# A change to a kernel

A Trainium2 kernel in raw Bass. Each change is traced through the code before it is run; then its result is given, and at the end why.

## The inputs

The reference program's inputs, by name, type and shape:

~~~text
x: float32 [2, 1024, 256]
cond_1024: float32 [2, 256]
L0_cond_router_w: float32 [8, 256]
L0_cond_router_t_w: float32 [8, 256]
L0_cond_router_bias: float32 [8]
L0_cond_sw1: float32 [512, 256]
L0_cond_sw3: float32 [512, 256]
L0_cond_sw2: float32 [256, 512]
L0_cond_rw1: float32 [8, 128, 256]
L0_cond_rw2: float32 [8, 256, 128]
L0_attn_inproj_f: float32 [256, 1024]
L0_attn_conv_w_f: float32 [512, 4]
L0_attn_conv_b_f: float32 [512]
L0_attn_xproj_f: float32 [512, 48]
L0_attn_dt_w_f: float32 [16, 512]
L0_attn_dt_b_f: float32 [512]
L0_attn_Alog_f: float32 [512, 16]
L0_attn_Dp_f: float32 [512]
L0_attn_outproj_f: float32 [512, 256]
L0_attn_inproj_b: float32 [256, 1024]
L0_attn_conv_w_b: float32 [512, 4]
L0_attn_conv_b_b: float32 [512]
L0_attn_xproj_b: float32 [512, 48]
L0_attn_dt_w_b: float32 [16, 512]
L0_attn_dt_b_b: float32 [512]
L0_attn_Alog_b: float32 [512, 16]
L0_attn_Dp_b: float32 [512]
L0_attn_outproj_b: float32 [512, 256]
L0_attn_gate_w: float32 [512, 256]
L0_attn_gate_b: float32 [256]
L0_attn_proj_w: float32 [256, 256]
L0_attn_proj_b: float32 [256]
L0_ffn_phi: float32 [256, 64, 32]
L0_ffn_W: float32 [64, 256, 256]
L0_ffn_b: float32 [64, 256]
~~~

## The kernel

This version passes the check below. Parts that the changes do not touch are left out, as marked.

~~~python
import itertools
from contextlib import ExitStack
import numpy as np
import concourse.bass as bass
from concourse import mybir
F32 = mybir.dt.float32
F32R = mybir.dt.float32r
ALU = mybir.AluOpType
ACT = mybir.ActivationFunctionType
AX_X = mybir.AxisListType.X
P = 128
BATCH, SEQ, DM = 2, 1024, 256
TOKENS = BATCH * SEQ
CT = 512
KC = DM // P
# ... lines 16 to 21 stand in the diff
    return mm
def wait(eng, semaphore, value):
    if isinstance(value, int) and value <= 0:
        return
    eng.wait_ge(semaphore, value)
def moe_phase(nc, a, cond, ahead):
    with ExitStack() as ctx:
        def sb(name, shape, dtype=F32):
            return ctx.enter_context(nc.sbuf_tensor("moe_" + name, shape, dtype))
        def ps(name, shape):
            return ctx.enter_context(nc.psum_tensor("moe_" + name, shape, F32))
        def sem(name):
            return ctx.enter_context(nc.semaphore("moe_" + name))
        NT = TOKENS // P
        CB, NC = SEQ // CT, TOKENS // CT
        TPB = SEQ // P
        HB = 4
        xT = sb("xT", [P, KC, TOKENS])
        sw1, sw3 = sb("sw1", [P, KC, SHARED]), sb("sw3", [P, KC, SHARED])
        sw2 = sb("sw2", [P, SU, DM])
        rw1, rw2 = sb("rw1", [P, KC, EXPERTS * P]), sb("rw2", [P, EXPERTS, DM])
        x_s = [sb(f"x_s{i}", [P, KC, TOKENS], F32R) for i in range(2)]
        w1_s = [sb(f"w1_s{i}", [P, KC, UNITS * P], F32R) for i in range(2)]
# ... lines 45 to 51 stand in the diff
                  (sw2[:], w2_s, (slice(0, SU), slice(None)))]
        SPLITS += [(rw1[:, k, :], w1_s, (k, slice(SHARED, UNITS * P))) for k in range(KC)]
        SPLITS += [(rw2[:, e:e + SU, :], w2_s, (slice(SU + e, 2 * SU + e), slice(None))) for e in range(0, EXPERTS, SU)]
        SPLITS += [(xT[:, :, c * CT:(c + 1) * CT], x_s, (slice(None), slice(c * CT, (c + 1) * CT))) for c in range(1, NC)]
        X0, SW1, SW3, SW2, RW1, RW2, X1 = 1, 2, 3, 4, 6, 8, 9
# ... lines 57 to 95 stand in the diff
                  for flat in (sw3[:].rearrange("p k c -> p (k c)"), sw2[:].rearrange("p u c -> p (u c)"),
                               rw2_flat[:, 0:KC * CT], rw2_flat[:, KC * CT:2 * KC * CT])]
        raw_in, fold_done = sem("raw_in"), sem("fold_done")
        block = ctx.enter_context(nc.Block())
        @block.sync
        def _(sp):
            def load_raw(d):
                wait(sp, fold_done, len(pieces) * d)
                sp.dma_start(raw[:], a["inwu"][d]).then_inc(raw_in, 16)
                sp.dma_start(rw1[:].rearrange("p k c -> p (k c)"), a["convw"][d].partition_broadcast(P)).then_inc(raw_in, 16)
            def store_folded(d):
                sp.wait_ge(fold_done, len(pieces) * (d + 1))
# ... lines 108 to 127 stand in the diff
                if c == 2:
                    for cc in range(KC):
                        sp.wait_ge(stored[0][cc], 2 * 16)
                    ahead.load_tokens(sp, cond, 0)
                for cc in range(KC):
                    sp.wait_ge(second_read, KC * c + cc + 1)
                    sp.dma_start(cond[2 * b, :, cc, h * CT:(h + 1) * CT], out_sb[:, cc, :]
                                 ).then_inc(stored[0][cc], 16)
                    sp.wait_ge(turned_back, KC * c + cc + 1)
                    sp.dma_start(cond[2 * b + 1, :, cc, (CB - 1 - h) * CT:(CB - h) * CT], rev_sb[:, cc, :]
                                 ).then_inc(stored[1][cc], 16)
                if c < 2:
                    store_folded(c)
                if c == 0:
                    load_raw(1)
            for slot in stored[0] + stored[1]:
                sp.wait_ge(slot, 16 * NC)
# ... lines 145 to 194 stand in the diff
                            wait(pe, second_read, KC * c)
                        mm = split_products(nc, second[:, cc, :], [w[:, u, cc * P:(cc + 1) * P] for w in w2_s],
                                            [h[:, u % HB, :] for h in hid_s], u == 0, u == UNITS - 1)
                        if u == UNITS - 1:
                            mm.then_inc(second_done, 1)
# ... lines 200 to 212 stand in the diff
            def high(s):
                if s == 0:
                    act.wait_ge(loaded_x[0], 16)
                elif s < X1 - 1:
                    act.wait_ge(loaded_w[(0, 1, 2, 3, 3, 4, 4)[s - 1]], 16)
# ... lines 218 to 229 stand in the diff
                    act.wait_ge(hid_used, (UNITS - 1) * c + u - HB + 1)
                else:
                    wait(act, second_done, KC * c)
                nc.scalar.activation(hid_s[0][:, u % HB, :], hid[:, u % 2, :], ACT.Copy).then_inc(hid_high, 1)
            def chunk(c, first_chunk=False):
                for u in range(UNITS):
                    act.wait_ge(first_done, 2 * (UNITS * c + u) + 1)
# ... lines 237 to 244 stand in the diff
                for cc in range(KC):
                    act.wait_ge(second_done, KC * c + cc + 1)
                    wait(act, stored[0][cc], 16 * c)
                    wait(act, turned_back, KC * (c - 1) + cc + 1)
                    nc.scalar.activation(out_sb[:, cc, :], second[:, cc, :], ACT.Copy,
                                         scale=1.0 / (1 + TOP_K)).then_inc(second_read, 1)
            chunk(0, first_chunk=True)
            with act.Fori(1, NC) as c:
                chunk(c)
# ... lines 254 to 259 stand in the diff
            for d in range(2):
                pool.wait_ge(raw_in, 2 * 16 * (d + 1))
                wait(pool, ahead.folded, len(pieces) * 16 * d)
                for i, piece in enumerate(pieces):
                    half, c = divmod(i, KC)
                    own = slice(half * DC // 2, (half + 1) * DC // 2)
                    columns = raw[:, c, :].rearrange("p (d c) -> p d c", d=DC)[:, own].unsqueeze(2)
                    nc.gpsimd.tensor_tensor(piece, columns.to_broadcast([P, DC // 2, TAPS, P]), taps_wide[:, own], ALU.mult
                                            ).then_inc(fold_done, 1)
        @block.vector
        def _(dve):
            links = [0]
            def link(ins):
# ... lines 273 to 335 stand in the diff
DC = DIN // P
GROUPS = 2 * BATCH
HALVES = SEQ // CT
D32 = 32
NG, NJ, NI = P // D32, NST * D32 // P, P // D32
PERIODS = GROUPS * DC
UPP = NJ * NI
UNITS_ALL = PERIODS * UPP
# ... lines 344 to 359 left out
def pe_chores(k, p, r):
    n = k + 1
    more, done = n < GROUPS, k > 0
    if r == 0:
        step = [("t", k, p + 1)] if p + 1 < DC else [("t", n, 0)] if more else []
# ... lines 365 to 393 left out
class GateLoads:
    def __init__(self, nc, ctx):
        self.weights = ctx.enter_context(nc.sbuf_tensor("gate_weights", [P, 2 * KC, DM], F32))
        self.bias = ctx.enter_context(nc.sbuf_tensor("gate_bias", [P, KC], F32))
        self.loaded = ctx.enter_context(nc.semaphore("gate_loaded"))
    def load(self, sp, a):
        for dst, name in ((self.weights, "gatew"), (self.bias, "gateb")):
            sp.dma_start(dst[:], a[name]).then_inc(self.loaded, 16)
class FirstLoads:
    def __init__(self, nc, ctx, fold):
        def sb(name, shape):
            return ctx.enter_context(nc.sbuf_tensor("scan_" + name, shape, F32))
# ... lines 406 to 418 left out
    def load_vectors(self, sp, a):
        for dst, name in ((self.vec, "vecs"), (self.neg_a, "alog"), (self.one_row, "one_row"), (self.xw, "xw"), (self.dtw, "dtw"),
                          (self.taps, "taps")):
            sp.dma_start(dst[:], a[name]).then_inc(self.vecs, 16)
# ... lines 423 to 431 left out
def mamba_phase(nc, a, cond, bc_rows, dd_rows, y_all, ahead):
    with ExitStack() as ctx:
        def sb(name, shape):
            return ctx.enter_context(nc.sbuf_tensor("scan_" + name, shape, F32))
        def ps(name, shape):
            return ctx.enter_context(nc.psum_tensor("scan_" + name, shape, F32))
        def sem(name):
            return ctx.enter_context(nc.semaphore("scan_" + name))
# ... lines 440 to 444 left out
        ident, sel = sb("ident", [P, P]), sb("sel", [P, D32])
# ... lines 446 to 487 left out
        def step_add(engine, eng, w):
            eng.wait_ge(soft, (HALVES + 2) * (w + 1))
            freed(eng, *(("t", *divmod(w, DC), h) for h in range(HALVES)))
            engine.tensor_tensor(dd[:, 0, :], dd[:, 0, :], dd[:, 1, :], ALU.add).then_inc(delta_done, 1)
        def step_du(engine, eng, w):
# ... lines 493 to 495 left out
            engine.tensor_tensor(dd[:, 1, :], dd[:, 0, :], uc[:, k % 2, dc, :], ALU.mult).then_inc(du_done, 1)
# ... lines 497 to 501 left out
        def _(sp):
# ... lines 503 to 505 left out
            def load_rows(k, j):
# ... lines 507 to 511 left out
                for i in range(2):
                    src = bc_rows[k][i * NST + NG * j:i * NST + NG * (j + 1), :]
                    sp.dma_start(bc[:, j, i, :], src.unsqueeze(0).to_broadcast([D32, NG, SEQ])).then_inc(bc_in[j], 16)
# ... lines 515 to 518 left out
            def load_rep(w, i):
# ... lines 520 to 526 left out
                src = dd_rows[w % 2][i * D32:(i + 1) * D32].rearrange("d k t -> d (k t)")
                sp.dma_start(rep[:, e % REPS].rearrange("p k t -> p (k t)"),
                             src.unsqueeze(1).to_broadcast([D32, NG, 2 * SEQ])).then_inc(rep_in[e % REPS], 16)
# ... lines 530 to 540 left out
            for dst, name in ((ident, "ident"), (sel, "sel")):
                sp.dma_start(dst[:], a[name]).then_inc(consts_in, 16)
# ... lines 543 to 591 left out
        def _(pe):
# ... lines 593 to 612 left out
            def first_in_proj(dc, h):
                out, done = claim(("u", 0, dc, h))
# ... lines 615 to 617 left out
                mm.then_inc(done, 1)
# ... lines 619 to 627 left out
            def x_proj(k, h):
                out, done = claim(("x", k, h))
# ... lines 630 to 633 left out
                mm.then_inc(done, 1)
            def step_size(k, dc, h):
                out, done = claim(("t", k, dc, h))
                freed(pe, *(("x", k, i) for i in range(HALVES)))
                nc.tensor.matmul(out, dtw[:, k % 2, dc * P:(dc + 1) * P], dbl[0:DTR + 1, h * CT:(h + 1) * CT],
                                 start=True, stop=True).then_inc(done, 1)
            def z_gate(k, dc, h):
                out, done = claim(("z", k, dc, h))
# ... lines 642 to 646 left out
                mm.then_inc(done, 1)
            def out_proj(k, cc, h):
                out, done = claim(("o", k, cc, h))
# ... lines 650 to 654 left out
                mm.then_inc(done, 1)
# ... lines 656 to 697 left out
        def _(act):
# ... lines 699 to 707 left out
            def first_conv(dc, h):
                x, free = ready(act, "u", 0, dc, h)
                nc.scalar.activation(u0[:, dc, TAPS - 1 + h * CT:TAPS - 1 + (h + 1) * CT], x, ACT.Copy).then_inc(u0_done, 1)
                nc.scalar.activation(uc[:, 0, dc, h * CT:(h + 1) * CT], x, ACT.Identity, scale=taps[:, dc, TAPS - 1:TAPS],
                                     bias=vec[:, 0, 0, dc:dc + 1]).then_inc(free, 1)
# ... lines 713 to 902 left out
NEXP, SLOTS = 64, 32
NP = NEXP * SLOTS
NCH = NP // CT
MT = SEQ // P
# ... lines 907 to 909 left out
def mix_phase(nc, a, y_all, x1_rows, x1_stored, kept, gates):
    xt_s, xm_s = kept["xt_s"], kept["xm_s"]
    with ExitStack() as ctx:
        def sb(name, shape):
            return ctx.enter_context(nc.sbuf_tensor("mix_" + name, shape, F32))
        def ps(name, shape):
            return ctx.enter_context(nc.psum_tensor("mix_" + name, shape, F32))
        def sem(name):
            return ctx.enter_context(nc.semaphore("mix_" + name))
        NC, CB = TOKENS // CT, SEQ // CT
        gw, gb, loaded_w = gates.weights, gates.bias, gates.loaded
# ... lines 921 to 931 left out
        whole = sb("whole", [P, 2, CT])
# ... lines 933 to 937 left out
        loaded_x = [sem(f"loaded_x{b}") for b in range(BATCH)]
# ... lines 939 to 941 left out
        turned, turn_high, low_done = (sem(n) for n in ("turned", "turn_high", "low_done"))
# ... lines 943 to 993 left out
        def _(pe):
# ... lines 995 to 1004 left out
            def project(c):
                pe.wait_ge(y_done, KC * (c + 1))
                for cc in range(KC):
                    if c >= 1:
                        pe.wait_ge(res_done, KC * (c - 1) + cc + 1)
                    for k in range(KC):
                        mm = nc.tensor.matmul(pp[:, cc, :], pw[:, k, cc * P:(cc + 1) * P], y[:, c % 2, k, :],
                                              start=(k == 0), stop=(k == KC - 1))
                    mm.then_inc(proj_mm, 1)
            def turn(g):
# ... lines 1015 to 1021 left out
                for q in range(4):
                    cc, m = q % 2, 2 * j + q // 2
                    src = x1[:, cc, b * SEQ:(b + 1) * SEQ] if kind == 0 else xm_t[:, cc, b, :]
                    mm = nc.tensor.transpose(tr[:, g % 2, q * P:(q + 1) * P], src[:, m * P:(m + 1) * P], kept["ident"][:])
# ... lines 1026 to 1041 left out
        def _(act):
# ... lines 1043 to 1060 left out
            def turned_out(g):
# ... lines 1062 to 1067 left out
                else:
                    high = nc.scalar.activation(xm_s[0][:, b, 2 * j:2 * j + 2, :],
# ... lines 1070 to 1129 left out
        def _(dve):
            links = [2]
            def link(ins):
                links[0] += 1
                ins.then_inc(chain, 1)
                dve.wait_ge(chain, links[0])
# ... lines 1136 to 1146 left out
            def threshold(b, ccs):
                def each(step):
                    for cc in ccs:
                        step(cc, stat[:, KC * b + cc, :]).then_inc(chain, 1)
# ... lines 1151 to 1192 left out
            for j in range(TG):
# ... lines 1194 to 1198 left out
                nc.vector.tensor_tensor(xm_s[1][tile], tr[:, g % 2, :].rearrange("p (m d) -> p m d", m=2),
                                        xm_s[0][tile].bitcast(F32), ALU.subtract).then_inc(turn_read[g % 2], 1)
# ... lines 1201 to 1205 left out
def ffn_phase(nc, a, x1_rows, kept, out):
    xt_s, xm_s, half_sum, phi, phi_s, ident = (kept[n] for n in ("xt_s", "xm_s", "half_sum", "phi", "phi_s", "ident"))
    loaded_phi, phi_split = kept["loaded_phi"], kept["phi_split"]
    with ExitStack() as ctx:
        def sb(name, shape, dtype=F32):
            return ctx.enter_context(nc.sbuf_tensor("ffn_" + name, shape, dtype))
        def ps(name, shape):
            return ctx.enter_context(nc.psum_tensor("ffn_" + name, shape, F32))
        def sem(name):
            return ctx.enter_context(nc.semaphore("ffn_" + name))
# ... lines 1216 to 1229 left out
        part = sb("part", [P, NCH, MT, BATCH])
        den, rden = sb("den", [P, MT, BATCH]), sb("rden", [P, MT, BATCH])
# ... lines 1232 to 1239 left out
        tanh_done, split_done, exp_done = sem("tanh_done"), sem("split_done"), sem("exp_done")
# ... lines 1241 to 1251 left out
        def _(sp):
# ... lines 1253 to 1256 left out
            def chunk(c, final=False):
                for j in range(JT):
                    sp.wait_ge(y_mm, JT * (c - 1) + j + 1)
                    sp.dma_start(wt[:, j], a["ew"][bass.ds(c * JT + j, 1)].rearrange("o p n k e -> (o p) n k e")
                                 ).then_inc(w_loaded[j], 16)
                sp.wait_ge(y_sb, JT * c)
                sp.dma_start(ebias[:], a["ebias"][:, bass.ds(c * JT, JT), :]).then_inc(loaded_b, 16)
                if not final:
                    sp.wait_ge(phi_split, c + 1)
                    sp.dma_start(phi[:], a["phi"][:, :, bass.ds((c + 1) * CT, CT)]).then_inc(loaded_phi, 16)
# ... lines 1267 to 1284 left out
        def _(pe):
            def logits(c, m):
# ... lines 1287 to 1307 left out
            def gather(c, m, b):
                pe.wait_ge(split_done, 2 * (MT * c + m) + 2)
# ... lines 1310 to 1334 left out
            def experts(c, j, first):
# ... lines 1336 to 1342 left out
                elif j == 1:
                    pe.wait_ge(et_act if first else et_dve, MT * (c + 1))
# ... lines 1345 to 1347 left out
                for b in range(BATCH):
                    for k in range(KC):
                        for n in range(XPT):
                            mm = nc.tensor.matmul(bank[n * SLOTS:(n + 1) * SLOTS, b * DM:(b + 1) * DM],
                                                  slots[:, b, k, j * P + n * SLOTS:j * P + (n + 1) * SLOTS],
                                                  wt[:, j, n, k, :], start=(k == 0), stop=(k == KC - 1),
                                                  tile_position=(0, n * SLOTS))
                mm.then_inc(y_mm, 1)
            def chunk(c, first):
                for m in range(MT):
                    logits(c, m)
                    if not first:
                        combine(c - 1, m)
                    if m >= 1:
                        tile_rest(c, m - 1, first)
                tile_rest(c, MT - 1, first)
                for j in range(JT):
                    experts(c, j, first)
# ... lines 1366 to 1371 left out
        def _(act):
            def turn_out(c, m):
                act.wait_ge(et_turned, 2 * (MT * c + m) + 1)
                wait(act, out_done, MT * (c - 1) + m + 1)
                nc.scalar.activation(et[:, 0, :, m * P:(m + 1) * P], tb[:].rearrange("p (j s) -> p j s", j=JT),
                                     ACT.Copy).then_inc(et_act, 1)
            def chunk(c, final=False):
                for m in range(MT):
                    t = MT * c + m
                    wait(act, diff_done, t - 1)
                    for b in range(BATCH):
                        act.wait_ge(l_done, BATCH * t + b + 1)
                        nc.scalar.activation(lsb[:, m % 2, b, :], lg[:, b, :], ACT.Copy).then_inc(l_copied, 1)
                    act.wait_ge(diff_done, t + 1)
                    nc.scalar.activation(tanh[:], tanh[:], ACT.Tanh, scale=0.5
                                         ).then_inc(tanh_done, 1)
                    if m >= 1:
                        turn_out(c, m - 1)
                    act.wait_ge(nm_ready, t + 1)
                    wait(act, et_turned, 2 * (t - 1))
                    for b in range(BATCH):
                        nc.scalar.activation(ex[:, m % 2, b, :], lsb[:, m % 2, b, :], ACT.Exp,
                                             bias=nmax[:, bass.ds(c + 1, 1), m, b],
                                             accum_out=part[:, bass.ds(c, 1), m, b]).then_inc(exp_done, 1)
                    nc.scalar.activation(alpha[:, bass.ds(c, 1), m, :], drop[:, bass.ds(c, 1), m, :], ACT.Exp
                                         ).then_inc(alpha_done, 1)
                turn_out(c, MT - 1)
                act.wait_ge(slots_step, 2 * MT * (c + 1) - 1)
                wait(act, y_mm, JT * c)
                for cc in range(KC):
                    nc.scalar.activation(slots[:, 0, cc, :], sl[:, 0, cc, :], ACT.Identity, scale=-0.5,
                                         bias=half_sum[:, cc, 0:1]).then_inc(sl_act, 1)
                if not final:
                    act.wait_ge(loaded_phi, 16 * (c + 2))
                    act.wait_ge(l_done, BATCH * MT * (c + 1))
                    nc.scalar.activation(phi_s[0][:], phi[:], ACT.Copy).then_inc(phi_high, 1)
# ... lines 1408 to 1417 left out
        def _(dve):
            links = [0]
            def link(ins):
                links[0] += 1
                ins.then_inc(chain, 1)
                dve.wait_ge(chain, links[0])
# ... lines 1424 to 1429 left out
            def add_output(c, m, last=False):
# ... lines 1431 to 1433 left out
                for b in range(BATCH):
                    step = nc.vector.scalar_tensor_tensor(acc[:, m, b, :], acc[:, m, b, :], alpha[:, bass.ds(c, 1), m, b],
                                                          bank[:, b * DM:(b + 1) * DM], ALU.mult, ALU.add)
                step.then_inc(acc_done, 1)
            def chunk(c, first=False, final=False):
                for m in range(MT):
                    t = MT * c + m
                    dve.wait_ge(l_copied, BATCH * (t + 1))
                    nc.vector.tensor_reduce(lmax[:, m, :], lsb[:, m % 2], AX_X, ALU.max, negate=True).then_inc(small, 1)
# ... lines 1443 to 1447 left out
                    nc.vector.tensor_tensor(drop[:, bass.ds(c, 1), m, :], nmax[:, bass.ds(c + 1, 1), m, :],
                                            nmax[:, bass.ds(c, 1), m, :], ALU.subtract).then_inc(nm_ready, 1)
                    wait(dve, split_done, 2 * t)
# ... lines 1451 to 1456 left out
                    nc.vector.tensor_copy(tanh_s[0][:, m % 2, :], tanh[:]).then_inc(split_done, 1)
                    dve.wait_ge(split_done, 2 * t + 1)
                    nc.vector.tensor_tensor(tanh_s[1][:, m % 2, :], tanh[:], tanh_s[0][:, m % 2, :].bitcast(F32),
                                            ALU.subtract).then_inc(split_done, 1)
# ... lines 1461 to 1489 left out
            for c in range(1, NCH):
                link(nc.vector.tensor_tensor(den[:], den[:], alpha[:, c], ALU.mult))
                link(nc.vector.tensor_tensor(den[:], den[:], part[:, c], ALU.add))
            link(nc.vector.reciprocal(rden[:], den[:]))
            for m in range(MT):
# ... lines 1495 to 1497 left out
                for b in range(BATCH):
                    last = nc.vector.scalar_tensor_tensor(xres[:, m % 2, b, :], acc[:, m, b, :], rden[:, m, b:b + 1],
                                                          xres[:, m % 2, b, :], ALU.mult, ALU.add)
                last.then_inc(res_done, 1)
def ffn_inputs(i):
    g = {k: np.asarray(v) for k, v in i.items()}
    w = g["L0_ffn_W"].reshape(NP // P, XPT, KC, P, DM).transpose(0, 3, 1, 2, 4)
    b = g["L0_ffn_b"].reshape(NP // P, XPT, 1, DM)
    return {
        "phi": rows(g["L0_ffn_phi"].reshape(DM, NP)), "ew": np.ascontiguousarray(w),
        "ebias": np.broadcast_to(b, (NP // P, XPT, SLOTS, DM)).reshape(NP // P, P, DM).transpose(1, 0, 2),
    }
CONST = {
    "ident": np.eye(P, dtype=np.float32),
    "sel": np.repeat(np.eye(D32, dtype=np.float32), P // D32, axis=0),
    "one_row": np.eye(XROWS, dtype=np.float32)[:, DTR:DTR + 1],
    "tri": np.broadcast_to(np.tril(np.ones((EXPERTS, EXPERTS), np.float32), -1)[None], (P, EXPERTS, EXPERTS)),
}
def rows(w, k=P):
    w = np.asarray(w)
# ... lines 1518 to 1526 stand in the diff
        "rw2T": np.ascontiguousarray(g["L0_cond_rw2"].transpose(2, 0, 1)),
    }
def mix_and_ffn(nc, a, y_all, x1_rows, out, gates):
    with ExitStack() as ctx:
        kept = {name: ctx.enter_context(nc.sbuf_tensor(name, shape, F32)) for name, shape in (
            ("ident", [P, P]),
            ("phi", [P, KC, CT]),
            ("half_sum", [P, KC, BATCH]),
        )}
        for name, shape in (("xt_s", [P, KC, BATCH, SEQ]), ("xm_s", [P, BATCH, MT, DM]), ("phi_s", [P, KC, CT])):
            kept[name] = [ctx.enter_context(nc.sbuf_tensor(f"{name}{i}", shape, F32R)) for i in range(2)]
        for name in ("loaded_phi", "phi_split"):
            kept[name] = ctx.enter_context(nc.semaphore(name))
        x1_stored = [ctx.enter_context(nc.semaphore(f"x1_stored{q}")) for q in range(2)]
        mix_phase(nc, a, y_all, x1_rows, x1_stored, kept, gates)
        ffn_phase(nc, a, x1_rows, kept, out)
def build(nc, a, out):
    cond = nc.dram_tensor("cond", [GROUPS, P, KC, SEQ], F32).ap()
    bc_rows = nc.dram_tensor("bc_rows", [GROUPS, 2 * NST, SEQ], F32).ap()
    dd_rows = nc.dram_tensor("dd_rows", [2, P, 2, SEQ], F32).ap()
# ... lines 1547 to 1549 left out
    with ExitStack() as outer:
# ... lines 1551 to 1554 left out
        gates = GateLoads(nc, outer)
# ... lines 1556 to 1567 left out
~~~

## The check

Each version is built for the chip and then run in the instruction-level simulator with its race detector on. The run must end, and the outputs must be finite and agree with the reference within bounds. A version can fail by a data race, a semaphore race, a deadlock, NaN or inf, wrong values, a read of memory that it has not written, or a refusal by the build. The simulator fills memory that was never written with NaN and refuses most reads of bytes that still belong to an earlier tile.

## Change 1, to the kernel above

~~~diff
--- before.py
+++ after.py
@@ -16,6 +16,7 @@
 SHARED, EXPERTS, EXPERT_H, TOP_K = 512, 8, 128, 2
 SU = SHARED // P
 UNITS = SU + EXPERTS
+E32 = 32
 def split_products(nc, out, lhs, rhs, first, last):
     for i, (x, y) in enumerate(((0, 0), (0, 1), (1, 0))):
         mm = nc.tensor.matmul(out, lhs[x], rhs[y], start=first and i == 0, stop=last and i == 2)
@@ -45,7 +46,7 @@
         w3_s = [sb(f"w3_s{i}", [P, KC, SHARED], F32R) for i in range(2)]
         w2_s = [sb(f"w2_s{i}", [P, UNITS, DM], F32R) for i in range(2)]
         hid_s = [sb(f"hid_s{i}", [P, HB, CT], F32R) for i in range(2)]
-        comb_s = [sb(f"comb_s{i}", [P, CT // P, EXPERTS], F32R) for i in range(2)]
+        gates_s = sb("gates_s", [P, 2, CT], F32R)
         ident_s = sb("ident_s", [P, P], F32R)
         SPLITS = [(xT[:, :, 0:CT], x_s, (slice(None), slice(0, CT))),
                   (sw1[:], w1_s, (slice(None), slice(0, SHARED))), (sw3[:], w3_s, (slice(None), slice(None))),
@@ -57,39 +58,42 @@
         def part(s, i):
             _, parts, (rows, cols) = SPLITS[s]
             return parts[i][:, rows, cols]
-        rout = sb("rout", [P, KC, EXPERTS])
-        rout_t = sb("rout_t", [P, KC, EXPERTS])
+        rout = sb("rout", [P, KC, E32])
+        rout_t = sb("rout_t", [P, KC, E32])
         temb = sb("temb", [P, KC, BATCH])
-        temb_wide = sb("temb_wide", [P, KC, BATCH, P])
         bias = sb("bias", [P, EXPERTS])
         ident, tri = sb("ident", [P, P]), sb("tri", [P, EXPERTS, EXPERTS])
-        t_logit = sb("t_logit", [P, BATCH, EXPERTS])
-        prob, score, mask, comb = (sb(n, [P, NT, EXPERTS]) for n in ("prob", "score", "mask", "comb"))
+        t_logit, logit_sb = sb("t_logit", [P, 1]), sb("logit_sb", [P, CT])
+        prob, score, mask = (sb(n, [P, NT, EXPERTS]) for n in ("prob", "score", "mask"))
+        comb_wide = sb("comb_wide", [P, NT, E32])
+        comb = comb_wide[:, :, 0:EXPERTS]
         gt, eq = (sb(n, [P, NT, EXPERTS, EXPERTS]) for n in ("gt", "eq"))
         rank = sb("rank", [P, NT, EXPERTS])
         den, rden, big, half = (sb(n, [P, NT]) for n in ("den", "rden", "big", "half"))
         act_h = sb("act_h", [P, 2, CT])
         hid = sb("hid", [P, 2, CT])
-        out_sb, rev_sb = sb("out_sb", [P, KC, CT]), sb("rev_sb", [P, KC, CT])
+        out_sb, rev_sb = (t[:].rearrange("p t a b -> p (t a b)").rearrange("p (k t) -> p k t", k=KC) for t in (gt, eq))
         scratch = sb("scratch", [P, 8])
         first = ps("first", [P, 3, 2, CT])
         second = ps("second", [P, KC, CT])
-        loaded_router = sem("loaded_router")
+        loaded_router, loaded_ident = sem("loaded_router"), sem("loaded_ident")
         loaded_x = [sem(f"loaded_x{c}") for c in range(NC)]
         loaded_w = [sem(f"loaded_w{n}") for n in ("sw1", "sw3", "sw2", "rw1", "rw2")]
-        high_done, split_done = sem("high_done"), sem("split_done")
+        high_done, split_done, sw1_split = sem("high_done"), sem("split_done"), sem("sw1_split")
         ident_done, hid_high, hid_split = sem("ident_done"), sem("hid_high"), sem("hid_split")
         loaded_tri = sem("loaded_tri")
-        wide_made, logits_done, probs_done = sem("wide_made"), sem("logits_done"), sem("probs_done")
+        logits_done, logits_out, logits_turned, probs_done = (sem(n) for n in (
+            "logits_done", "logits_out", "logits_turned", "probs_done"))
         chain = sem("chain")
-        t_done, summed, comb_ready = sem("t_done"), sem("summed"), sem("comb_ready")
+        t_done, t_copied, padded, comb_ready = sem("t_done"), sem("t_copied"), sem("padded"), sem("comb_ready")
+        gates_turned, gates_ready = sem("gates_turned"), sem("gates_ready")
         first_done, act_done = sem("first_done"), sem("act_done")
         hid_done, hid_used = sem("hid_done"), sem("hid_used")
         second_done, second_read = sem("second_done"), sem("second_read")
         turned_back = sem("turned_back")
         stored = [[sem(f"stored{d}_{cc}") for cc in range(KC)] for d in range(2)]
-        logits = first[:, 2, 1, 0:NT * EXPERTS].rearrange("p (t e) -> p t e", e=EXPERTS)
-        t_part = first[:, 1, 1, 0:BATCH * EXPERTS].rearrange("p (b e) -> p b e", e=EXPERTS)
+        by_expert, by_token = second[:, 0, :], second[:, 1, :]
+        t_part, turned = first[:, 2, 1, 0:1], first[:, 1, 1, :]
         raw, taps_wide = sw1, rw1[:].rearrange("p k (d t c) -> p (k d) t c", d=DC // KC, t=TAPS)
         rw2_flat = rw2[:].rearrange("p e c -> p (e c)")
         pieces = [flat.rearrange("p (d t c) -> p d t c", d=DC // KC, t=TAPS)
@@ -108,20 +112,30 @@
                 for i, piece in enumerate(pieces):
                     half, c = divmod(i, KC)
                     sp.dma_start(ahead.fold[d][:, half * DC // 2:(half + 1) * DC // 2, c], piece).then_inc(ahead.folded, 16)
+            def load_x(c):
+                sp.dma_start(xT[:, :, c * CT:(c + 1) * CT], a["xT"][:, :, c * CT:(c + 1) * CT]).then_inc(loaded_x[c], 16)
+            weights = ((sw1, a["sw1T"]), (sw3, a["sw3T"]), (sw2, a["sw2T"]), (rw1, a["rw1T"]), (rw2, a["rw2T"]))
+            def load_w(i):
+                dst, src = weights[i]
+                sp.dma_start(dst[:], src).then_inc(loaded_w[i], 16)
             for dst, src in ((temb, a["temb_T"]), (rout_t, a["router_t_T"]), (rout, a["router_T"])):
                 sp.dma_start(dst[:], src).then_inc(loaded_router, 16)
-            for c in range(NC):
-                sp.dma_start(xT[:, :, c * CT:(c + 1) * CT], a["xT"][:, :, c * CT:(c + 1) * CT]).then_inc(loaded_x[c], 16)
+            load_x(0)
+            load_w(0)
+            for c in range(1, NC):
+                load_x(c)
+            sp.dma_start(ident[:], a["ident"]).then_inc(loaded_ident, 16)
+            load_w(1)
+            load_w(2)
             sp.dma_start(bias[:], a["router_bias"].partition_broadcast(P)).then_inc(loaded_tri, 16)
-            for dst, src in ((tri, a["tri"]), (ident, a["ident"])):
-                sp.dma_start(dst[:], src).then_inc(loaded_tri, 16)
-            for i, (dst, src) in enumerate(((sw1, a["sw1T"]), (sw3, a["sw3T"]), (sw2, a["sw2T"]), (rw1, a["rw1T"]),
-                                            (rw2, a["rw2T"]))):
-                sp.dma_start(dst[:], src).then_inc(loaded_w[i], 16)
+            sp.dma_start(tri[:], a["tri"]).then_inc(loaded_tri, 16)
+            load_w(3)
+            load_w(4)
             ahead.load_vectors(sp, a)
             ahead.load_z_weights(sp, a, 0)
             ahead.load_raw_weights(sp, a)
-            sp.wait_ge(split_done, len(SPLITS))
+            sp.wait_ge(split_done, len(SPLITS) - 1)
+            sp.wait_ge(sw1_split, 1)
             load_raw(0)
             for c in range(NC):
                 b, h = divmod(c, CB)
@@ -145,50 +159,70 @@
         @block.tensor
         def _(pe):
             pe.wait_ge(loaded_router, 3 * 16)
-            pe.wait_ge(wide_made, 1)
-            for b in range(BATCH):
+            for c in range(NC):
                 for k in range(KC):
-                    mm = nc.tensor.matmul(t_part[:, b, :], temb_wide[:, k, b, :], rout_t[:, k, :],
-                                          start=(k == 0), stop=(k == KC - 1))
+                    mm = nc.tensor.matmul(t_part[c * E32:(c + 1) * E32], rout_t[:, k, :], temb[:, k, c // CB:c // CB + 1],
+                                          start=(k == 0), stop=(k == KC - 1), tile_position=(0, c * E32))
             mm.then_inc(t_done, 1)
-            for t in range(NT):
-                if t % (CT // P) == 0:
-                    pe.wait_ge(loaded_x[t * P // CT], 16)
+            for c in range(NC):
+                pe.wait_ge(loaded_x[c], 16)
                 for k in range(KC):
-                    mm = nc.tensor.matmul(logits[:, t, :], xT[:, k, t * P:(t + 1) * P], rout[:, k, :],
-                                          start=(k == 0), stop=(k == KC - 1))
+                    mm = nc.tensor.matmul(by_expert[c * E32:(c + 1) * E32, :], rout[:, k, :], xT[:, k, c * CT:(c + 1) * CT],
+                                          start=(k == 0), stop=(k == KC - 1), tile_position=(0, c * E32))
             mm.then_inc(logits_done, 1)
-            pe.wait_ge(ident_done, 1)
-            def chunk(c, first_chunk=False):
-                xs = [[x_s[i][:, k, bass.ds(c * CT, CT)] for i in range(2)] for k in range(KC)]
-                def hidden(u):
-                    if first_chunk:
-                        pe.wait_ge(split_done, SW3 if u < SU else RW1)
-                        if u == 1:
-                            pe.wait_ge(summed, 1)
-                    elif u == 0:
-                        pe.wait_ge(split_done, X1 + c - 1)
-                    if u == SU:
-                        pe.wait_ge(comb_ready, 2 * (c + 1))
+            def turn_logits():
+                pe.wait_ge(loaded_ident, 16)
+                pe.wait_ge(logits_out, 1)
+                for t in range(CT // P):
+                    mm = nc.tensor.transpose(by_token[:, t * P:(t + 1) * P], logit_sb[:, t * P:(t + 1) * P], ident[:])
+                mm.then_inc(logits_turned, 1)
+            def turn_gates():
+                pe.wait_ge(comb_ready, 1)
+                pe.wait_ge(hid_done, 3 + 2)
+                for t in range(CT // P):
+                    for c in range(NC):
+                        mm = nc.tensor.matmul(turned[c * E32:(c + 1) * E32, t * P:(t + 1) * P],
+                                              comb_wide[:, c * CT // P + t, :], ident[:], start=True, stop=True,
+                                              tile_position=(0, c * E32))
+                mm.then_inc(gates_turned, 1)
+            def chunk(c):
+                xs = [[x_s[i][:, k, c * CT:(c + 1) * CT] for i in range(2)] for k in range(KC)]
+                def value(u):
+                    if c == 0:
+                        if u == 0:
+                            pe.wait_ge(sw1_split, 1)
+                        if u >= SU:
+                            pe.wait_ge(split_done, RW1 - 1)
+                        if u == SU:
+                            pe.wait_ge(gates_ready, 2)
+                    if u == 0:
+                        pe.wait_ge(split_done, X0 if c == 0 else X1 + c - 2)
                     pe.wait_ge(hid_done, UNITS * c + u + 1)
-                    value, factor = first[:, u % 3, 0, :], first[:, u % 3, 1, :]
                     for k in range(KC):
-                        mm = split_products(nc, value, [w[:, k, u * P:(u + 1) * P] for w in w1_s], xs[k], k == 0, k == KC - 1)
+                        mm = split_products(nc, first[:, u % 3, 0, :], [w[:, k, u * P:(u + 1) * P] for w in w1_s], xs[k],
+                                            k == 0, k == KC - 1)
                     mm.then_inc(first_done, 1)
+                def factor(u):
+                    out = first[:, u % 3, 1, :]
                     if u < SU:
+                        if c == 0 and u == 0:
+                            pe.wait_ge(split_done, SW3 - 1)
+                        if c == 0 and u == 2:
+                            pe.wait_ge(t_copied, 1)
                         for k in range(KC):
-                            mm = split_products(nc, factor, [w[:, k, u * P:(u + 1) * P] for w in w3_s], xs[k],
+                            mm = split_products(nc, out, [w[:, k, u * P:(u + 1) * P] for w in w3_s], xs[k],
                                                 k == 0, k == KC - 1)
                     else:
-                        for t in range(CT // P):
-                            for i in range(2):
-                                gates = comb_s[i][:, t, u - SU:u - SU + 1].to_broadcast([P, P])
-                                mm = nc.tensor.matmul(factor[:, t * P:(t + 1) * P], gates, ident_s[:],
-                                                      start=(i == 0), stop=(i == 1))
+                        row = c * E32 + u - SU
+                        for i in range(2):
+                            mm = nc.tensor.matmul(out, ident_s[:, row:row + 1].to_broadcast([P, P]), gates_s[:, i, :],
+                                                  start=(i == 0), stop=(i == 1))
                     mm.then_inc(first_done, 1)
                 def project(u):
-                    if first_chunk:
-                        pe.wait_ge(split_done, SW2 if u < SU else RW2)
+                    if c == 0:
+                        pe.wait_ge(split_done, SW2 - 1 if u < SU else RW2 - 1)
+                        if u == 0:
+                            pe.wait_ge(probs_done, 1)
                     pe.wait_ge(hid_split, UNITS * c + u + 1)
                     for cc in range(KC):
                         if u == 0:
@@ -200,13 +234,21 @@
                         elif cc == KC - 1:
                             mm.then_inc(hid_used, 1)
                 for u in range(UNITS):
-                    hidden(u)
+                    if c == 0 and u == SU:
+                        turn_gates()
+                        project(u - 2)
+                        value(u)
+                        factor(u)
+                        continue
+                    value(u)
+                    if c == 0 and u == 0:
+                        turn_logits()
+                    factor(u)
                     if u >= 2:
                         project(u - 2)
                 project(UNITS - 2)
                 project(UNITS - 1)
-            chunk(0, first_chunk=True)
-            with pe.Fori(1, NC) as c:
+            for c in range(NC):
                 chunk(c)
         @block.scalar
         def _(act):
@@ -218,12 +260,21 @@
                 else:
                     act.wait_ge(loaded_x[s - X1 + 2], 16)
                 nc.scalar.activation(part(s, 0), SPLITS[s][0], ACT.Copy).then_inc(high_done, 1)
-            for s in range(SW3):
-                high(s)
-            act.wait_ge(loaded_tri, 3 * 16)
+            high(X0 - 1)
+            high(SW1 - 1)
+            act.wait_ge(t_done, 1)
+            nc.scalar.activation(t_logit[:], t_part, ACT.Copy).then_inc(t_copied, 1)
+            act.wait_ge(t_copied, 1)
+            act.wait_ge(logits_done, 1)
+            nc.scalar.activation(logit_sb[:], by_expert, ACT.Identity, bias=t_logit[:]).then_inc(logits_out, 1)
+            high(SW3 - 1)
+            act.wait_ge(loaded_ident, 16)
             nc.scalar.activation(ident_s[:], ident[:], ACT.Copy).then_inc(ident_done, 1)
-            act.wait_ge(summed, 1)
-            nc.scalar.activation(prob[:], score[:], ACT.Sigmoid).then_inc(probs_done, 1)
+            high(SW2 - 1)
+            act.wait_ge(logits_turned, 1)
+            nc.scalar.activation(prob[:].rearrange("p (c t) e -> p t c e", c=NC),
+                                 by_token.rearrange("p (t c e) -> p t c e", c=NC, e=E32)[:, :, :, 0:EXPERTS], ACT.Sigmoid
+                                 ).then_inc(probs_done, 1)
             def high_hidden(c, u):
                 act.wait_ge(hid_done, UNITS * c + u + 1 + 3)
                 if u >= HB:
@@ -237,8 +288,8 @@
                     act.wait_ge(hid_done, UNITS * c + u + 2)
                     nc.scalar.activation(act_h[:, u % 2, :], first[:, u % 3, 0, :],
                                          ACT.Silu if u < SU else ACT.Gelu).then_inc(act_done, 1)
-                    if first_chunk and SW3 + u < len(SPLITS):
-                        high(SW3 + u)
+                    if first_chunk and SW2 + u < len(SPLITS):
+                        high(SW2 + u)
                     if u >= 1:
                         high_hidden(c, u - 1)
                 high_hidden(c, UNITS - 1)
@@ -254,6 +305,8 @@
         @block.gpsimd
         def _(pool):
             for s in range(len(SPLITS)):
+                if s == SW1 - 1:
+                    continue
                 pool.wait_ge(high_done, s + 1)
                 nc.gpsimd.tensor_tensor(part(s, 1), SPLITS[s][0], part(s, 0).bitcast(F32), ALU.subtract
                                         ).then_inc(split_done, 1)
@@ -273,63 +326,67 @@
                 links[0] += 1
                 ins.then_inc(chain, 1)
                 dve.wait_ge(chain, links[0])
-            dve.wait_ge(loaded_router, 3 * 16)
-            nc.vector.tensor_copy(temb_wide[:], temb[:].unsqueeze(3).to_broadcast([P, KC, BATCH, P])
-                                  ).then_inc(wide_made, 1)
             nc.vector.memset(scratch[:], 0.0).then_inc(hid_done, 3)
-            dve.wait_ge(t_done, 1)
-            link(nc.vector.tensor_copy(t_logit[:], t_part))
-            dve.wait_ge(logits_done, 1)
-            for b in range(BATCH):
-                step = nc.vector.tensor_tensor(score[:, b * TPB:(b + 1) * TPB, :], logits[:, b * TPB:(b + 1) * TPB, :],
-                                               t_logit[:, b, :].unsqueeze(1).to_broadcast([P, TPB, EXPERTS]), ALU.add)
-            step.then_inc(summed, 1)
-            dve.wait_ge(loaded_tri, 3 * 16)
+            nc.vector.memset(comb_wide[:], 0.0).then_inc(padded, 1)
+            dve.wait_ge(high_done, SW1)
+            nc.vector.tensor_tensor(part(SW1 - 1, 1), SPLITS[SW1 - 1][0], part(SW1 - 1, 0).bitcast(F32), ALU.subtract
+                                    ).then_inc(sw1_split, 1)
+            def product(c, u):
+                dve.wait_ge(first_done, 2 * (UNITS * c + u) + 2)
+                dve.wait_ge(act_done, UNITS * c + u + 1)
+                wait(dve, hid_split, UNITS * c + u - 1)
+                nc.vector.tensor_tensor(hid[:, u % 2, :], act_h[:, u % 2, :], first[:, u % 3, 1, :], ALU.mult
+                                        ).then_inc(hid_done, 1)
+            def low_hidden(c, u):
+                dve.wait_ge(hid_high, UNITS * c + u + 1)
+                nc.vector.tensor_tensor(hid_s[1][:, u % HB, :], hid[:, u % 2, :], hid_s[0][:, u % HB, :].bitcast(F32),
+                                        ALU.subtract).then_inc(hid_split, 1)
+            dve.wait_ge(loaded_tri, 2 * 16)
             dve.wait_ge(probs_done, 1)
             link(nc.vector.tensor_tensor(score[:], prob[:], bias[:].unsqueeze(1).to_broadcast([P, NT, EXPERTS]), ALU.add))
             other = score[:].unsqueeze(2).to_broadcast([P, NT, EXPERTS, EXPERTS])
             own = score[:].unsqueeze(3).to_broadcast([P, NT, EXPERTS, EXPERTS])
             link(nc.vector.tensor_tensor(gt[:], other, own, ALU.is_gt))
+            product(0, 0)
             link(nc.vector.tensor_tensor(eq[:], other, own, ALU.is_equal))
+            low_hidden(0, 0)
+            product(0, 1)
             link(nc.vector.tensor_tensor(eq[:], eq[:], tri[:].unsqueeze(1).to_broadcast([P, NT, EXPERTS, EXPERTS]), ALU.mult))
             link(nc.vector.tensor_tensor(gt[:], gt[:], eq[:], ALU.add))
+            low_hidden(0, 1)
+            product(0, 2)
             link(nc.vector.tensor_reduce(rank[:], gt[:], AX_X, ALU.add))
             link(nc.vector.tensor_scalar(mask[:], rank[:], float(TOP_K), None, ALU.is_lt))
-            link(nc.vector.tensor_tensor(comb[:], prob[:], mask[:], ALU.mult))
-            link(nc.vector.tensor_reduce(den[:], comb[:], AX_X, ALU.add))
+            dve.wait_ge(padded, 1)
+            link(nc.vector.tensor_tensor(comb, prob[:], mask[:], ALU.mult))
+            link(nc.vector.tensor_reduce(den[:], comb, AX_X, ALU.add))
             link(nc.vector.tensor_scalar(big[:], den[:], 1e-9, None, ALU.is_gt))
             link(nc.vector.tensor_scalar(half[:], big[:], -1.0 / TOP_K, 1.0 / TOP_K, ALU.mult, ALU.add))
+            low_hidden(0, 2)
+            product(0, 3)
             link(nc.vector.tensor_scalar(den[:], den[:], 1e-9, None, ALU.add))
             link(nc.vector.reciprocal(rden[:], den[:]))
             link(nc.vector.tensor_tensor(rden[:], rden[:], big[:], ALU.mult))
-            link(nc.vector.tensor_tensor(comb[:], comb[:], rden[:].unsqueeze(2).to_broadcast([P, NT, EXPERTS]), ALU.mult))
+            link(nc.vector.tensor_tensor(comb, comb, rden[:].unsqueeze(2).to_broadcast([P, NT, EXPERTS]), ALU.mult))
             link(nc.vector.tensor_tensor(mask[:], mask[:], half[:].unsqueeze(2).to_broadcast([P, NT, EXPERTS]), ALU.mult))
-            link(nc.vector.tensor_tensor(comb[:], comb[:], mask[:], ALU.add))
-            def chunk(c):
-                wait(dve, first_done, 2 * UNITS * c)
-                whole = comb[:, bass.ds(c * (CT // P), CT // P), :]
-                nc.vector.tensor_copy(comb_s[0][:], whole).then_inc(comb_ready, 1)
-                dve.wait_ge(comb_ready, 2 * c + 1)
-                nc.vector.tensor_tensor(comb_s[1][:], whole, comb_s[0][:].bitcast(F32), ALU.subtract
-                                        ).then_inc(comb_ready, 1)
-                def low_hidden(u):
-                    dve.wait_ge(hid_high, UNITS * c + u + 1)
-                    nc.vector.tensor_tensor(hid_s[1][:, u % HB, :], hid[:, u % 2, :], hid_s[0][:, u % HB, :].bitcast(F32),
-                                            ALU.subtract).then_inc(hid_split, 1)
-                for u in range(UNITS):
-                    dve.wait_ge(first_done, 2 * (UNITS * c + u) + 2)
-                    dve.wait_ge(act_done, UNITS * c + u + 1)
-                    wait(dve, hid_split, UNITS * c + u - 1)
-                    nc.vector.tensor_tensor(hid[:, u % 2, :], act_h[:, u % 2, :], first[:, u % 3, 1, :],
-                                            ALU.mult).then_inc(hid_done, 1)
-                    if u >= 1:
-                        low_hidden(u - 1)
-                low_hidden(UNITS - 1)
+            nc.vector.tensor_tensor(comb, comb, mask[:], ALU.add).then_inc(comb_ready, 1)
+            low_hidden(0, 3)
+            dve.wait_ge(gates_turned, 1)
+            nc.vector.tensor_copy(gates_s[:, 0, :], turned).then_inc(gates_ready, 1)
+            dve.wait_ge(gates_ready, 1)
+            nc.vector.tensor_tensor(gates_s[:, 1, :], turned, gates_s[:, 0, :].bitcast(F32), ALU.subtract
+                                    ).then_inc(gates_ready, 1)
+            def chunk(c, done=0):
+                for u in range(done, UNITS):
+                    product(c, u)
+                    if u > done or (u and not done):
+                        low_hidden(c, u - 1)
+                low_hidden(c, UNITS - 1)
                 for cc in range(KC):
                     dve.wait_ge(second_read, KC * c + cc + 1)
                     wait(dve, stored[1][cc], 16 * c)
                     nc.vector.tensor_copy(rev_sb[:, cc, :], out_sb[:, cc, ::-1]).then_inc(turned_back, 1)
-            chunk(0)
+            chunk(0, done=SU)
             with dve.Fori(1, NC) as c:
                 chunk(c)
 DIN, NST, DTR, TAPS = 512, 16, 16, 4
@@ -1518,9 +1575,11 @@
     return np.ascontiguousarray(w.reshape(w.shape[0] // k, k, -1).transpose(1, 0, 2))
 def moe_inputs(i):
     g = {k: np.asarray(v) for k, v in i.items()}
+    def padded(w):
+        return rows(np.pad(w, ((0, E32 - EXPERTS), (0, 0))).T)
     return {
         "xT": rows(g["x"].reshape(TOKENS, DM).T), "temb_T": rows(g["cond_1024"].T),
-        "router_T": rows(g["L0_cond_router_w"].T), "router_t_T": rows(g["L0_cond_router_t_w"].T),
+        "router_T": padded(g["L0_cond_router_w"]), "router_t_T": padded(g["L0_cond_router_t_w"]),
         "router_bias": g["L0_cond_router_bias"],
         "sw1T": rows(g["L0_cond_sw1"].T), "sw3T": rows(g["L0_cond_sw3"].T), "sw2T": rows(g["L0_cond_sw2"].T),
         "rw1T": rows(g["L0_cond_rw1"].transpose(2, 0, 1).reshape(DM, -1)),
~~~

### Trace

1. The hunks, in order.
- `E32 = 32` is new. `comb_s` gives way to `gates_s` [P,2,512].
- `rout` and `rout_t` widen to 32 columns, `temb_wide` goes, and `t_logit` becomes [P,1]. `logit_sb` and `comb_wide` are new, and `comb` is now a slice of `comb_wide`.
- `out_sb` and `rev_sb` become views of `gt` and `eq`. The semaphores `loaded_ident`, `sw1_split`, `logits_out`, `logits_turned`, `t_copied`, `padded`, `gates_turned` and `gates_ready` are new.
- PSUM views: `by_expert` is bank 6, `by_token` bank 7, `t_part` lies in bank 5, `turned` is bank 3.
- Sync queue: loads are reordered, and the final split wait is 10 plus `sw1_split`.
- Tensor queue: router products go by column tile, `turn_logits` and `turn_gates` are added, `hidden` splits into `value` and `factor`, and the dynamic loop becomes unrolled.
- Scalar queue: the order of `high` changes, bias and sigmoid move, and `SW3 + u` becomes `SW2 + u`.
- Gpsimd queue: skips s = 1. Vector queue: sw1 low part, and routing interleaved with units 0 to 3.
- Inputs: router weights are padded to 32 rows.

2. Does skipping s = 1 break the split counts? `SPLITS` has 11 entries: x0, sw1, sw3, sw2, rw1 twice, rw2 twice, x1 to x3. Gpsimd gives counts x0=1, sw3=2, sw2=3, rw1=5, rw2=7, x1=8, x3=10. The waits are `X0`=1, `SW3 - 1`=2, `SW2 - 1`=3, `RW1 - 1`=5, `RW2 - 1`=7, and `X1 + c - 2`=8, 9, 10. All match. The sync wait is 10. sw1 is covered by `pe.wait_ge(sw1_split, 1)`.

3. Is `high` called once for each s? The prologue does 0, 1, 2, 3. The chunk does `high(SW2 + u)` = 4..10 for u = 0..6. Each s is called once, in order, so `high_done` matches `s + 1`.

4. Router products. Each `t_part[c * E32:(c + 1) * E32]` has stationary [128,32] and moving [128,1], at column tile (0, 32c). The four accumulation groups are in four quadrants. The Trainium skill's PSUM page says that a first matmul clears bits in the quadrants it writes, so the groups stay apart. `by_expert` has the same form with 512 columns, exactly one bank. The padding fills all 32 rows, so all 128 partitions of both regions are written. `bias=t_logit[:]` follows `act.wait_ge(t_copied, 1)`.

5. Layout of the turned logits. The transpose of block t puts row 32c+e in column 128t+32c+e, which matches `"p (t c e)"`. The output `prob` goes as (c t) with t_global = 4c+t, the same order as tokens. The sizes agree: 4 x 4 x 8 on both sides.

6. PSUM reuse. Factor(2) writes bank 5 and waits for `t_copied`. Project(0) writes banks 6 and 7 and waits for `probs_done`, which follows both reads. `turn_gates` writes bank 3 after `hid_done` ≥ 5, that is 3 from the memset plus products 0 and 1; product 1 is the last reader of bank 3. Factor(4) overwrites bank 3 after `gates_ready` ≥ 2. These close.

7. The aliases. `gt` holds 16·8·8 = 1024 floats, as does [2,512]. `out_sb` is written by scalar after `second_done`, which needs all twelve units of chunk 0, later than the routing that reads `gt` and `eq`. Memory use falls.

8. First trips of chunk 0, to see whether the vector queue's new order can be served. Scalar, for each u: wait `first_done` ≥ 2u+1, wait `hid_done` ≥ u+2, activation, `high`, then `if u >= 1` it does `high_hidden(c, u - 1)`. So `hid_high` reaches 1 at u=1, 2 at u=2, 3 at u=3, and 4 only at u=4.
- Vector `product(0,0)`: `first_done` ≥ 2 and `act_done` ≥ 1, served.
- `low_hidden(0,0)`: `hid_high` ≥ 1, needs scalar u=1 and value(1), `first_done` 3. Value(1) needs `hid_done` ≥ 2, served by the memset.
- `product(0,1)`: `hid_done` becomes 5. `low_hidden(0,1)`: `hid_high` ≥ 2, needs value(2), `first_done` 5, served.
- `product(0,2)`: needs factor(2), served; `hid_done` becomes 6. `low_hidden(0,2)`: `hid_high` ≥ 3, needs scalar u=3 and value(3), `first_done` 7. Tensor reaches value(3) after project(0), which needs `hid_split` ≥ 1 and `probs_done`, both given.
- `product(0,3)`: `first_done` ≥ 8, `act_done` ≥ 4, served; `hid_done` becomes 7.

9. Next on vector: the final `comb` add increments `comb_ready`. Then comes `low_hidden(0, 3)`, which is `dve.wait_ge(hid_high, 4)`. Who gives the fourth `hid_high`? Scalar at u=4, behind `act.wait_ge(first_done, 2 * (UNITS * c + u) + 1)` = 9. Units 0 to 3 give 8 increments, and the ninth is at the end of value(4).

10. What does tensor need before value(4)? At u = `SU` = 4 it runs `turn_gates()`: `comb_ready` ≥ 1 is met, `hid_done` ≥ 5 is met, and `gates_turned` is incremented. `project(2)` needs `hid_split` ≥ 3, which `low_hidden(0,2)` gave. `value(4)` in chunk 0 then reaches `if u == SU: pe.wait_ge(gates_ready, 2)` before its matmuls.

11. Who increments `gates_ready`? Only the two vector instructions after `dve.wait_ge(gates_turned, 1)`, and both come after `low_hidden(0, 3)` in the vector program. The waits form a ring: vector waits for `hid_high` = 4, scalar for `first_done` = 9, tensor for `gates_ready` = 2, and vector has not passed its wait.

12. Can anything else break the ring? The scalar loop is fully printed and calls `high_hidden(c, UNITS - 1)` only after the loop, so unit 3 has no earlier call. `hid_high` has no other incrementer in the printed code. Project(2) and project(1) do not touch `first_done` on any path. Gpsimd only raises `split_done`. In the old code nothing on vector's side of the gates stood behind `low_hidden(3)`: the gates for a chunk were made before its first unit. The ring is new and does not depend on timing.

13. Does some other fault come sooner? `comb_wide` is zeroed and `padded` is waited for before the `comb` write. `logit_sb`, `ident` and `gates_s` are each guarded by a semaphore before their reads. `ident_s` broadcast as the stationary operand has the same shape as the old `comb_s` broadcast. `act_h[:, 0]` for u=2 waits `hid_done` ≥ 4, product 0. No earlier race, refusal or unwritten read appears up to the stall.

14. Forecast: the counts, layouts and PSUM hand-overs hold, but on every schedule chunk 0 stops at unit 4, with vector, scalar and tensor waiting on each other through `hid_high`, `first_done` and `gates_ready`. The expected failure is a deadlock.

Verdict before the run: it deadlocks (chance of passing: 3 in 100).

### Result

The version deadlocked.

~~~text
DeadlockException: Deadlock detected!
simulate(): machine quiescent with 15 timeline(s) still parked — deadlock:
  Core 0: DVE waits for ACT, ACT waits for PE, PE waits for DVE.
  The program has branches, so an instruction said to be still to come may never run.
  Core 0: DVE is stuck at I-1447 (TensorTensor, kernel.py:342): moe_hid_high (Sem122) is 3 and must be >= 4. ACT I-1096 (Activation
~~~

## Trying a fix

Steps 9 to 11 found it: `moe_hid_high` at 3, needing 4, is DVE in `low_hidden(0, 3)`; ACT awaits `value(4)`, PE awaits `gates_ready`. Only `factor(4)` reads `gates_s` and overwrites `turned`, so moving that wait there frees `value(4)` and keeps the vector order.

~~~diff
--- before.py
+++ after.py
@@ -194,6 +194,4 @@
                         if u >= SU:
                             pe.wait_ge(split_done, RW1 - 1)
-                        if u == SU:
-                            pe.wait_ge(gates_ready, 2)
                     if u == 0:
                         pe.wait_ge(split_done, X0 if c == 0 else X1 + c - 2)
@@ -214,4 +212,6 @@
                                                 k == 0, k == KC - 1)
                     else:
+                        if c == 0 and u == SU:
+                            pe.wait_ge(gates_ready, 2)
                         row = c * E32 + u - SU
                         for i in range(2):
~~~

`value(4)` needs only `hid_done` ≥ 5 and its splits, and writes bank 2, whose last reader preceded product 1. `first_done` reaches 9, `hid_high` 4, then both gate copies run before `factor(4)` overwrites bank 3. No count changes. `ident_s` stays ordered through `probs_done`, a later scalar instruction that tensor awaits. The remaining risk is a race or wrong value past unit 4, which the stall hid. Chance of passing: 86 in 100.

The patched version passed the check.

The pass confirms that the ring is gone, and the check found no race or wrong value behind it; the patched version was not run on a chip. The patch cures the fault and gives up nothing: `value(4)` may now run before the gates are copied. "Only `factor(4)` reads `gates_s`" is false: every `factor(u)` with u ≥ `SU` reads it, in all chunks. Nor does it alone overwrite `turned`: every later `factor(u)` with u % 3 = 1 writes bank 3 too. `factor(4)` is the first after `turn_gates`, and tensor order covers the rest.

## Why change 1 failed

A wait must not stand on a queue ahead of an increment on which its own fulfilment depends. The rule comes from the code. Before the change, vector made a chunk's gates ahead of its first unit, so no drain step of that chunk (`low_hidden`) stood before them. The hang page of the Trainium skill names unsatisfiable semaphore waits as a usual cause of a hang, so a chip would likely hang too; not run.

The trace in hindsight. The forecast was right. Steps 8 to 11 decided it, and they hold: the message confirms the stuck count and the order of the three engines. The patched version's pass settles the doubts closed in steps 2 to 7 and 13, as far as the simulator checks them. One remark in step 12 is too wide: gpsimd does not only raise `split_done`, since its later fold loop also raises `fold_done`, but neither semaphore is in the ring.

To carry over. When a queue puts one unit's drain step ahead of the production of an operand for the next unit, check whether the drain's semaphore is raised by an engine that itself first waits for a result of that next unit, and whether that result is held back until the operand is there. Only both together close a ring: the patched version keeps the first and removes the second.
